# A change to a kernel

A Trainium2 kernel in raw Bass. Each change is traced through the code before it is run; then its result is given, and at the end why.

## The inputs

From the reference program:

~~~python
kernel_name = 'mk_xattn_ffn_d1_seqx_r4_d366f7'
~~~

The reference program's inputs, by name, type and shape:

~~~text
x: float32 [2, 1024, 256]
ctx_1024: float32 [2, 77, 256]
L0_xattn_ln_m_g: float32 [256]
L0_xattn_ln_m_b: float32 [256]
L0_xattn_ln_l_g: float32 [256]
L0_xattn_ln_l_b: float32 [256]
L0_xattn_Wq: float32 [256, 1024]
L0_xattn_Wkv: float32 [256, 2048]
L0_xattn_Wout: float32 [1024, 256]
L0_ffn_group_centroids: float32 [8, 256]
L0_ffn_expert_centroids: float32 [32, 256]
L0_ffn_bias: float32 [32]
L0_ffn_wg: float32 [32, 256, 512]
L0_ffn_wu: float32 [32, 256, 512]
L0_ffn_wd: float32 [32, 512, 256]
L0_ffn_sg: float32 [256, 512]
L0_ffn_su: float32 [256, 512]
L0_ffn_sd: float32 [512, 256]
~~~

## The kernel

This version passes the check below. Parts that the changes do not touch are left out, as marked.

~~~python
from contextlib import ExitStack
import concourse.bass as bass
from concourse import mybir
F32 = mybir.dt.float32
F32R = mybir.dt.float32r
I32 = mybir.dt.int32
U32 = mybir.dt.uint32
ALU = mybir.AluOpType
ACT = mybir.ActivationFunctionType
AX = mybir.AxisListType
P = 128
class Chain:
    def __init__(self, eng, sem):
        self.eng, self.sem, self.n = eng, sem, 0
    def done(self, ins):
        self.n += 1
        ins.then_inc(self.sem, 1)
    def wait(self):
        self.eng.wait_ge(self.sem, self.n)
QUADS = 4
KEY_TILES = 9
PROJECT = [("k", 0), ("k", 1), ("q", 0), ("q", 1), ("k", 2)]
def attention_plan():
    def projections(b, before=None):
        events = []
        for n, (kind, i) in enumerate(PROJECT):
            events.append((kind, b, i))
            if before is not None:
                events += [("av", before, part) for part in ((0, 1), (2, 3), (4, 5), (6,), (7, 8))[n]]
        q0 = b * QUADS
        events += [("v", b, 0), ("max", q0, 0), ("v", b, 1), ("max", q0, 1)]
        if before is not None:
            events.append(("norm", before))
        events += [("v", b, 2), ("max", q0, 2), ("max", q0, 3)]
        if before == 2 * QUADS - 1:
            events += [("out", before, 0), ("out", before, 1)]
        return events
    loop = []
    for b in range(2):
        q0 = b * QUADS
        if b:
            loop += [(ev, 0) for ev in projections(b, q0 - 1)]
        loop.append((("row", q0), 0))
        for q in range(q0, q0 + QUADS):
            for kt in range(KEY_TILES):
                loop.append((("st", q, kt), 0))
                if q > q0:
                    loop.append((("av", q - 1, kt), 0))
                if q + 1 < q0 + QUADS:
                    if kt in (0, 1, 3, 5):
                        loop.append((("max", q + 1, (0, 1, 3, 5).index(kt)), 0))
                    if kt == 7:
                        loop.append((("row", q + 1), 0))
                if kt == 0 and q >= q0 + 2:
                    loop.append((("norm", q - 2), 0))
                if q == q0 + 3 and kt in (4, 6):
                    loop.append((("out", q - 2, kt // 2 - 2), 0))
                if q == q0 and b and kt in (4, 6):
                    loop.append((("out", q - 1, kt // 2 - 2), 0))
                if q == 7 and kt == 6:
                    loop.append((("w", 0), 1))
        loop.append((("norm", q0 + 2), 0))
    last = 2 * QUADS - 1
    loop += [(ev, 0 if ev[1] == last else 1) for ev in projections(0, last)]
    before = [("w", 0)] + projections(0)
    ring = [ev for ev in before if ev[0] in ("k", "q", "v")] + [("out", last, 0), ("out", last, 1)]
    ring += [ev for ev, ahead in loop if ev[0] in ("k", "q", "v", "row", "out") and ev not in ring]
    return [(ev, 0) for ev in before], loop, ring
def xattn_moe(nc, x, ctx_in, ln_m_g, ln_m_b, ln_l_g, ln_l_b, Wq, Wkv, Wout, group_c, expert_c, e_bias,
              wg, wu, wd, sg, su, sd, out):
    B, S, D = x.shape
    CT = ctx_in.shape[1]
    INNER = Wq.shape[1]
    DH = 64
    H = INNER // DH
    HP = H // 2
    DT = D // P
    QT_N = S // P
    NT = B * QT_N
    NTOK = B * S
    KEYS = S + CT
    KT_N = QT_N + 1
    G, E = group_c.shape[0], expert_c.shape[0]
    TOPG, TOPK = G // 2, 4
    PER_G = E // G
    HID = wg.shape[2]
    HT = HID // P
    CAP = max(1, int(NTOK / E * TOPK * 1.25))
    CTL = -(-CAP // P)
    CROWS = -(-CAP // CTL)
    CAP_TILES = [(c, min(CROWS, CAP - c)) for c in range(0, CAP, CROWS)]
    SLOTS = E * CAP
    ROWS = NTOK + CAP
    EPS = 1e-5
    GE = G + E
    JOBS_A = B * DT * 2 + DT
    BEFORE, LOOP, RING = attention_plan()
    LAST = [item for item in LOOP if item[1] == 0]
    JOBS_HP = len(RING)
    J_CEN = JOBS_A + 8
    J_HT = JOBS_A + HP * JOBS_HP + 2
    assert DT == 2 and KT_N == KEY_TILES
    J_SHARED = J_HT + NT // 4 * DT
    J_EXPERT = J_SHARED + NT
    assert JOBS_A % 2 == JOBS_HP % 2 == J_SHARED % 2 == J_EXPERT % 2 == 0
    NCHUNK = NTOK // 512
    HI_HP = 10
    WPIECES = 4
    tbl = nc.dram_tensor("slot_table", [SLOTS + NTOK * TOPK, 2], I32, kind="Internal").ap()
    hrows = nc.dram_tensor("h_rows", [ROWS, D], F32, kind="Internal").ap()
    acc = nc.dram_tensor("acc_rows", [ROWS, D], F32, kind="Internal").ap()
    with ExitStack() as stack:
        def sb(name, shape, dt=F32):
            return stack.enter_context(nc.sbuf_tensor(name, shape, dt))
        def sem(name):
            return stack.enter_context(nc.semaphore(name))
# ... lines 117 to 122 left out
        W = DT * HID
        R_KV, R_REST = 2 * DT * B * KEYS, 6 * W + 2 * HT * 512
        arena_r = sb("arena_r", [P, R_KV + R_REST], F32R)
        arena = sb("arena", [P, max(6 * W + 4 * CTL * D + 4 * D + 4 * 512, 2 * KT_N * (512 + P) + DT * 3 * P + 2 * 512)])
        def carver(mem, start=0):
            at = [start]
            def carve(words, pattern=None, **dims):
                at[0] += words
                part = mem[:, at[0] - words:at[0]]
                return part.rearrange(pattern, **dims) if pattern else part
            return carve
# ... lines 134 to 149 left out
        hid_hi, hid_lo = (carve(HT * 512, "p (k n) -> p k n", k=HT) for _ in range(2))
# ... lines 151 to 156 left out
        def gate_up(w, i):
            return w[:, i * W:(i + 1) * W].rearrange("p (k n) -> p k n", k=DT)
        def down_of(w):
            return w[:, 2 * W:3 * W].rearrange("p (k n) -> p k n", k=HT)
# ... lines 161 to 167 left out
        ident = sb("ident", [P, P])
# ... lines 169 to 175 left out
        cen = sb("cen", [GE, D])
        cstat = sb("cstat", [GE, 4])
        cT = sb("cT", [P, DT, GE])
# ... lines 179 to 193 left out
        before = sb("before", [P, NT, E])
# ... lines 195 to 197 left out
        slot = sb("slot", [P, NT, TOPK], I32)
# ... lines 199 to 201 left out
        ROWK = [slice(0, DH), slice(DH, P)]
        OTHER = [slice(DH, P), slice(0, DH)]
        MROW = [slice(DH, DH + 4), slice(0, 4)]
# ... lines 205 to 207 left out
        ps_m = stack.enter_context(nc.psum_tensor("ps_m", [P, 3, 512], F32))
        ps_st = stack.enter_context(nc.psum_tensor("ps_st", [P, 2, 512], F32))
        ps_o = stack.enter_context(nc.psum_tensor("ps_o", [P, 512], F32))
        ps_t = [stack.enter_context(nc.psum_tensor(f"ps_t{i}", [P, 512], F32)) for i in range(2)]
        scores_m = ps_m[:, :, :].rearrange("p a n -> p (a n)")
        ey_bank = (ps_o, ps_m[:, 2, :])
# ... lines 214 to 226 left out
        z_ready = sem("z_ready")
        job_ready = [sem(f"job_ready{i}") for i in range(2)]
        job_free = [sem(f"job_free{i}") for i in range(2)]
# ... lines 230 to 261 left out
        hid_done = sem("hid_done")
# ... lines 263 to 271 left out
        ey_ready = sem("ey_ready")
        ysb_ready = sem("ysb_ready")
        ysb_free = sem("ysb_free")
        add_out = sem("add_out")
        final_out = sem("final_out")
        def job_of(ev, last=False):
            j = JOBS_A + RING.index(ev)
            if ev[:2] == ("out", 2 * QUADS - 1):
                j += JOBS_HP - (8 if last else 0)
            return j
        def bank_free(eng, j, more=0):
            eng.wait_ge(job_free[j % 2], j // 2 + 1 + more)
        def job_done(eng, j, more=0):
            eng.wait_ge(job_free[j % 2], j // 2 + 2 + more)
        def job_filled(eng, j, more=0):
            eng.wait_ge(job_ready[j % 2], j // 2 + 1 + more)
        block = stack.enter_context(nc.Block())
# ... lines 289 to 306 left out
            def load_pair(hp):
                for i, (w, col) in enumerate(((Wq, 0), (Wkv, 0), (Wkv, INNER))):
                    sp.dma_start(w_hp[:, :, i, :],
                                 w[:, bass.ds(hp * P + col, P)].rearrange("(k p) n -> p k n", p=P))\
                      .then_inc(w_in, 16)
# ... lines 312 to 315 left out
            def load_weights(slot, gate, up, down):
                for i, w in enumerate((gate, up, down)):
                    sp.dma_start(w_raw[slot][:, i * W:(i + 1) * W].rearrange("p (k n) -> p k n", n=w.shape[-1]),
                                 w).then_inc(ew_in[slot], 16)
            def of_expert(w, e):
                return w[bass.ds(e, 1)].rearrange("o (k p) n -> p (o k) n", p=P)
# ... lines 322 to 336 left out
            def load_ids(dst, e, done):
                sp.dma_start(dst[0:CROWS, 0:CTL - 1, :],
                             tbl[bass.ds(e * CAP, (CTL - 1) * CROWS), :].rearrange("(c p) w -> p c w", p=CROWS))\
                  .then_inc(done, 16)
                lo, rows = CAP_TILES[-1]
                sp.dma_start(dst[0:rows, CTL - 1, :], tbl[bass.ds(e * CAP + lo, rows), :]).then_inc(done, 16)
            def feed(par, turn, weights):
                e = turn * 2 + par
                sp.wait_ge(job_ready[1], (J_EXPERT // 2 - 2 + 1) + e)
                load_ids(ids_g[:, par], e, idg_in[par])
                if weights:
                    sp.wait_ge(w_lo_done, e * WPIECES)
                    load_weights((par + 1) % 2, *(of_expert(w, e) for w in (wg, wu, wd)))
                sp.wait_ge(ysb_free, e + 1)
                load_ids(ids_s[:, par], e, ids_in[par])
# ... lines 352 to 360 left out
        def _(pool):
# ... lines 362 to 393 left out
                seq.wait()
            pool.sem_inc(pair_consts, 1)
            pool.sem_inc(ysb_free, 2)
            def attend(events, pair):
                for ev, ahead in events:
                    hp = pair + ahead
                    if ev[0] == "k" and ev[2] == 2:
                        b = ev[1]
                        pool.wait_ge(pair_hi, hp * HI_HP + (b + 1) * 5)
                        pool.sem_inc(pool_step, 1)
                        for h in range(2):
                            pool.dma_start(k2[h][ROWK[h], 0:KEYS], k1[h][ROWK[h], 0:KEYS])\
                                .then_inc(copies_in[b], 16)
                            pool.dma_start(q1[h][OTHER[h], :], q1[h][ROWK[h], :]).then_inc(copies_in[b], 16)
                    if ev[0] == "norm":
                        own = ROWK[ev[1] % 2]
                        pool.wait_ge(rinv_ready, hp * 8 + ev[1] + 1)
                        pool.tensor_tensor(oT[own, :], oT[own, :], rinv[own, :], ALU.mult).then_inc(o_normed, 1)
            attend(BEFORE, 0)
            with pool.Fori(0, HP - 1) as hp:
                attend(LOOP, hp)
            attend(LAST, HP - 1)
            pool.wait_ge(init_out, 48)
            pool.wait_ge(slots_ready, 1)
            for t in range(NT):
# ... lines 419 to 422 left out
            def gather(par, turn):
                pool.wait_ge(hrows_out, 16 * (NT // 4))
                pool.wait_ge(idg_in[par], turn * 32 + 32)
                pool.sem_inc(pool_step, 1)
                for c, (_, rows) in enumerate(CAP_TILES):
                    pool.indirect_dma_start(
                        out=xg[par][0:rows, c, :], out_offset=None, in_=hrows[:, :],
                        in_offset=bass.IndirectOffsetOnAxis(ap=ids_g[0:rows, par, c, 0:1].bitcast(U32), axis=0))\
                        .then_inc(rows_in[par], 16)
# ... lines 432 to 454 left out
        def _(pe):
# ... lines 456 to 478 left out
            def product(ps, pairs):
                for n, (a, m) in enumerate(pairs):
                    mm = pe.matmul(ps, a, m, start=(n == 0), stop=(n == len(pairs) - 1))
                return mm
            def split_pairs(a_hi, a_lo, m_hi, m_lo):
                return [(a_hi, m_hi), (a_hi, m_lo), (a_lo, m_hi)]
            pe.wait_ge(kv_split, B * DT)
            pe.wait_ge(pair_consts, 1)
            pe.wait_ge(ones_ready, 1)
            pe.wait_ge(wout_in, 16)
            def attend(events, pair, last=False):
                for ev, ahead in events:
                    kind, a = ev[0], ev[1]
                    hp = pair + ahead
                    more = hp * (JOBS_HP // 2)
                    if ev in RING:
                        jn = job_of(ev, last)
                        bank = ps_t[jn % 2]
                        bank_free(pe, jn, more)
                    if kind in "kq":
# ... lines 499 to 546 left out
                    if kind == "av":
                        kt = ev[2]
                        if kt == 0:
                            pe.wait_ge(o_free, hp * 8 + a + 1)
                            job_done(pe, job_of(("v", a // QUADS, 1)), more)
                            job_done(pe, job_of(("v", a // QUADS, 2)), more)
                        pe.wait_ge(exp_done, hp * 72 + a * KT_N + kt + 1 + 2)
                        rows = P if kt < QT_N else CT
                        mm = pe.matmul(ps_o[:, :], vals[0:rows, kt, a % 2, :], probsT[0:rows, a % 2, kt, :],
                                       start=(kt == 0), stop=(kt == KT_N - 1))
                        if kt == KT_N - 1:
                            mm.then_inc(o_ready, 1)
                    if kind == "out":
                        pe.wait_ge(o_normed, hp * 8 + a + 1)
                        for i in range(2):
                            c = (ev[2] * 2 + i) * P
                            mm = pe.matmul(bank[:, i * D:(i + 1) * D], oT[:, c:c + P],
                                           wout_sb[:, bass.ds(hp, 1), :].rearrange("p o n -> p (o n)"),
                                           start=True, stop=True)
                        mm.then_inc(job_ready[jn % 2], 1)
            pe.wait_ge(w_in, 48)
            attend(BEFORE, 0)
            pe.wait_ge(z_ready, B + 2)
            for k in range(DT):
                j = J_CEN + k
                bank_free(pe, j)
                pe.transpose(ps_t[j % 2][:, 0:GE], cen[:, k * P:(k + 1) * P], ident[0:GE, 0:GE])\
                  .then_inc(job_ready[j % 2], 1)
            with pe.Fori(0, HP - 1) as hp:
                attend(LOOP, hp)
            attend(LAST, HP - 1, last=True)
            j = J_HT
            def turn_h(g):
                nonlocal j
                pe.wait_ge(h_ready, g + 1)
                for k in range(DT):
                    bank_free(pe, j)
                    for i in range(4):
                        mm = pe.transpose(ps_t[j % 2][:, i * P:(i + 1) * P],
                                          h_sb[:, g * 4 + i, k * P:(k + 1) * P], ident[:, :])
                    mm.then_inc(job_ready[j % 2], 1)
                    j += 1
# ... lines 589 to 604 left out
            def up(slot, width, x_hi, x_lo, g0):
                for ht in range(HT):
                    pe.wait_ge(gu_free, g0 + ht + 1)
                    c = slice(ht * P, (ht + 1) * P)
                    for i, bank in enumerate((ps_m, ps_st)):
                        w_h, w_l = gate_up(ws_hi[slot], i), gate_up(ws_lo[slot], i)
                        mm = product(bank[:, ht % 2, 0:width],
                                     [p for k in range(DT)
                                      for p in split_pairs(w_h[:, k, c], w_l[:, k, c], x_hi(k), x_lo(k))])
                    mm.then_inc(gu_ready, 1)
            def down_pairs(slot, lo, rows):
                d_h, d_l = down_of(ws_hi[slot]), down_of(ws_lo[slot])
                return [p for k in range(HT)
                        for p in split_pairs(hid_hi[:, k, lo:lo + rows], hid_lo[:, k, lo:lo + rows],
                                             d_h[:, k, :], d_l[:, k, :])]
            pe.wait_ge(w_lo_done, WPIECES)
            with pe.Fori(0, NCHUNK) as c:
                up(0, 512, lambda k: hT_hi[:, k, bass.ds(c * 512, 512)],
                   lambda k: hT_lo[:, k, bass.ds(c * 512, 512)], c * HT)
                for i in range(4):
                    jj = J_SHARED + i
                    bank_free(pe, jj, c * 2)
                    if i == 0:
                        pe.wait_ge(hid_done, c * HT + HT + 2)
                    product(ps_t[jj % 2][:, 0:D], down_pairs(0, i * P, P)).then_inc(job_ready[jj % 2], 1)
            def turn_rows(par, turn):
                pe.wait_ge(rows_in[par], turn * (16 * CTL) + 16 * CTL)
                for k in range(DT):
                    jj = J_EXPERT + par * DT + k
                    bank_free(pe, jj, turn * DT)
                    for c, (lo, rows) in enumerate(CAP_TILES):
                        mm = pe.transpose(ps_t[jj % 2][:, lo:lo + rows], xg[par][0:rows, c, k * P:(k + 1) * P],
                                          ident[0:rows, 0:rows])
                    mm.then_inc(job_ready[jj % 2], 1)
            def expert_up(par, turn):
                e = turn * 2 + par
                pe.wait_ge(w_lo_done, e * WPIECES + 2 * WPIECES)
                for k in range(DT):
                    job_done(pe, J_EXPERT + par * DT + k, turn * DT)
                up((par + 1) % 2, CAP, lambda k: xe_hi[:, k, :], lambda k: xe_lo[:, k, :],
                   NCHUNK * HT + turn * (2 * HT) + par * HT)
            def expert_down(par, turn):
                y0 = turn * (2 * CTL) + par * CTL
                pe.wait_ge(hid_done, NCHUNK * HT + turn * (2 * HT) + par * HT + HT + 2)
                for c, (lo, rows) in enumerate(CAP_TILES):
                    pe.wait_ge(ysb_ready, y0 + c + 1)
                    product(ey_bank[(par * CTL + c) % 2][0:rows, 0:D], down_pairs((par + 1) % 2, lo, rows))\
                        .then_inc(ey_ready, 1)
            turn_rows(0, 0)
            with pe.Fori(0, E // 2 - 1) as i:
                expert_up(0, i)
# ... lines 656 to 667 left out
        def _(dve):
# ... lines 669 to 677 left out
            def spread(src, sts, lo, n, rows=P):
                for t in range(n):
                    seq.done(dve.bn_stats(sts[0:rows, t, :], src[0:rows, t, :]))
                seq.wait()
                for t in range(n):
                    ins = dve.bn_aggr(mv[0:rows, lo + t, :], sts[0:rows, t, :])
                    seq.done(ins)
                seq.wait()
            def normed(dst, src, lo, n, rows=P):
                seq.done(dve.reciprocal(rstd[0:rows, lo:lo + n], std[0:rows, lo:lo + n]))
                seq.wait()
                for t in range(n):
                    seq.done(dve.tensor_scalar(dst[0:rows, t, :], src[0:rows, t, :], mv[0:rows, lo + t, 0:1],
                                               rstd[0:rows, lo + t:lo + t + 1], ALU.subtract, ALU.mult))
                seq.wait()
# ... lines 693 to 745 left out
            seq.done(dve.memset(vals[:, :, :, :], 1.0))
            seq.wait()
            dve.sem_inc(ones_ready, 1)
            def attend(events, pair, last=False):
                for ev, ahead in events:
                    kind, a = ev[0], ev[1]
                    hp = pair + ahead
                    more = hp * (JOBS_HP // 2)
                    if ev in RING:
                        jn = job_of(ev, last)
                        bank, free = ps_t[jn % 2], job_free[jn % 2]
                    if kind == "w":
                        dve.wait_ge(w_hi_ready, hp + 1)
                        dve.tensor_tensor(w_lo[:, :, :, :], w_hp[:, :, 0:2, :], w_hi[:, :, :, :].bitcast(F32),
                                          ALU.subtract).then_inc(w_split, 1)
                    if kind in "kq":
                        lo, w = ((0, 512), (512, 512), (S, CT))[ev[2]]
                        dve.wait_ge(pair_hi, hp * HI_HP + a * 5 + PROJECT.index((kind, ev[2])) + 1)
                        for h in range(2):
                            if kind == "k":
                                ins = dve.tensor_tensor(k1[h][OTHER[h], lo:lo + w], bank[ROWK[h], 0:w],
                                                        k1[h][ROWK[h], lo:lo + w].bitcast(F32), ALU.subtract)
                            else:
                                ins = dve.scalar_tensor_tensor(q2[h][ROWK[h], lo:lo + w], bank[ROWK[h], 0:w],
                                                               DH ** -0.5, q1[h][ROWK[h], lo:lo + w].bitcast(F32),
                                                               ALU.mult, ALU.subtract)
                        ins.then_inc(free, 1)
                    if kind == "max":
                        dve.wait_ge(max_ready, hp * 32 + a * 4 + ev[2] + 1)
                        c = MROW[a % 2].start + ev[2]
                        dve.tensor_reduce(neg[a % 2][:, c:c + 1], scores_m[:, 0:KEYS], AX.X, ALU.max, negate=True)\
                           .then_inc(max_done, 1)
                    if kind == "row":
                        r = MROW[a % 2]
                        c = a % QUADS // 2 * 512
                        job_filled(dve, jn, more)
                        dve.tensor_tensor(q2[a % 2][r, c:c + 512], bank[r, :],
                                          mask4[r, :, :].rearrange("p a n -> p (a n)"), ALU.mult).then_inc(free, 1)
                    if kind == "norm":
                        own = ROWK[a % 2]
                        dve.wait_ge(o_free, hp * 8 + a + 2)
                        dve.reciprocal(rinv[own, :], rinv[own, :]).then_inc(rinv_ready, 1)
                    if kind == "out":
                        t = a // QUADS * QT_N + a % QUADS // 2 * 4 + ev[2] * 2
                        job_filled(dve, jn, more)
                        dve.tensor_tensor(x_sb[:, t:t + 2, :], x_sb[:, t:t + 2, :],
                                          bank[:, :].rearrange("p (t n) -> p t n", t=2), ALU.add).then_inc(free, 1)
            attend(BEFORE, 0)
            for k in range(DT):
                jj = J_CEN + k
                job_filled(dve, jj)
                dve.tensor_copy(cT[:, k, :], ps_t[jj % 2][:, 0:GE]).then_inc(job_free[jj % 2], 1)
            with dve.Fori(0, HP - 1) as hp:
                attend(LOOP, hp)
            attend(LAST, HP - 1, last=True)
            def weights_lo(slot, idx, piece):
                c = slice(piece * 3 * W // WPIECES, (piece + 1) * 3 * W // WPIECES)
                dve.wait_ge(w_hi_done, idx + 1)
                dve.tensor_tensor(ws_lo[slot][:, c], w_raw[slot][:, c], ws_hi[slot][:, c].bitcast(F32),
                                  ALU.subtract).then_inc(w_lo_done, 1)
# ... lines 806 to 839 left out
            def top4(src, width):
                for t in range(NT):
                    seq.done(dve.max(top8[:, t, :], src[:, t, 0:width]))
                seq.wait()
                for t in range(NT):
                    seq.done(dve.max_index(top8i[:, t, :], top8[:, t, :], src[:, t, 0:width]))
                seq.wait()
                seq.done(dve.tensor_copy(topf[:, :, :], top8i[:, :, 0:TOPK]))
                seq.wait()
            def hot(dst, width):
                seq.done(dve.tensor_tensor(dst, topf[:, :, :].unsqueeze(3).broadcast_to([P, NT, TOPK, width]),
                                           iota_e[:, 0:width].unsqueeze(1).unsqueeze(1)
                                           .broadcast_to([P, NT, TOPK, width]), ALU.is_equal))
                seq.wait()
# ... lines 854 to 910 left out
            def hidden(g0, width, between=None):
                def low(ht):
                    dve.wait_ge(hid_hi_done, g0 + ht + 1)
                    dve.tensor_tensor(hid_lo[:, ht, 0:width], hid32[ht % 2][:, 0:width],
                                      hid_hi[:, ht, 0:width].bitcast(F32), ALU.subtract).then_inc(hid_done, 1)
                for ht in range(HT):
                    dve.wait_ge(hid_done, g0 + ht + 1)
                    dve.wait_ge(silu_done, g0 + ht + 1)
                    dve.tensor_tensor(hid32[ht % 2][:, 0:width], silu[ht % 2][:, 0:width],
                                      ps_st[:, ht % 2, 0:width], ALU.mult).then_inc(gu_free, 1)
                    if ht:
                        low(ht - 1)
                    if between:
                        between(ht)
                low(HT - 1)
# ... lines 926 to 936 left out
            def rows_lo(par, turn):
                for k in range(DT):
                    jn = J_EXPERT + par * DT + k
                    dve.wait_ge(xe_hi_done, turn * (2 * DT) + par * DT + k + 1)
                    dve.tensor_tensor(xe_lo[:, k, :], ps_t[jn % 2][:, 0:CAP], xe_hi[:, k, :].bitcast(F32),
                                      ALU.subtract).then_inc(job_free[jn % 2], 1)
            def expert(par, turn, more=True):
                n = turn * (2 * WPIECES) + (par + 2) * WPIECES
                hidden(NCHUNK * HT + turn * (2 * HT) + par * HT, CAP,
                       (lambda ht: weights_lo(par, n + ht, ht)) if more else None)
                if more:
                    rows_lo((par + 1) % 2, turn + par)
            for piece in range(WPIECES):
                weights_lo(1, WPIECES + piece, piece)
            rows_lo(0, 0)
            with dve.Fori(0, E // 2 - 1) as i:
# ... lines 953 to 957 left out
        def _(act):
            act.sem_inc(ysb_ready, 2)
            act.wait_ge(consts, 2)
            def root(n, lo, cnt, rows=P):
                act.wait_ge(var_ready, n)
                act.activation(std[0:rows, lo:lo + cnt], mv[0:rows, lo:lo + cnt, 1], ACT.Sqrt, bias=eps[0:rows, :])\
                   .then_inc(std_ready, 1)
# ... lines 965 to 977 left out
                    act.activation(kvT_hi[:, k, c], kvT[:, k, c], ACT.Copy).then_inc(kv_hi, 1)
            act.preload_act_table(ACT.Exp)
            act.sem_inc(exp_done, 2)
            def attend(events, pair, last=False):
                for ev, ahead in events:
                    kind, a = ev[0], ev[1]
                    hp = pair + ahead
                    if kind == "w":
                        act.wait_ge(w_in, hp * 48 + 48)
                        act.activation(w_hi[:, :, :, :], w_hp[:, :, 0:2, :], ACT.Copy).then_inc(w_hi_ready, 1)
                    if kind in "kq":
                        jn = job_of(ev, last)
                        lo, w = ((0, 512), (512, 512), (S, CT))[ev[2]]
                        job_filled(act, jn, hp * (JOBS_HP // 2))
                        for h in range(2):
                            ins = act.activation((k1 if kind == "k" else q1)[h][ROWK[h], lo:lo + w],
                                                 ps_t[jn % 2][ROWK[h], 0:w],
                                                 ACT.Copy, scale=1.0 if kind == "k" else DH ** -0.5)
                        ins.then_inc(pair_hi, 1)
                    if kind == "v":
                        t, n = ((0, 4), (4, 4), (8, 1))[ev[2]]
                        rows = P if t < QT_N else CT
                        jn = job_of(ev, last)
                        job_filled(act, jn, hp * (JOBS_HP // 2))
                        for h in range(2):
                            ins = act.activation(vals[0:rows, t:t + n, h, ROWK[h]],
                                                 ps_t[jn % 2][0:rows, 0:n * P]
                                                 .rearrange("p (t h d) -> p h t d", t=n, h=2)[:, h], ACT.Copy)
                        ins.then_inc(job_free[jn % 2], 1)
                    if kind == "av" and ev[2] == KT_N - 1:
                        own, sums = ROWK[a % 2], OTHER[a % 2]
                        act.wait_ge(o_ready, hp * 8 + a + 1)
                        act.activation(oT[own, :], ps_o[own, :], ACT.Copy)
                        act.activation(rinv[own, :], ps_o[sums, :], ACT.Copy).then_inc(o_free, 1)
                    if kind == "out" and ev[2] == 1:
                        job_filled(act, job_of(ev, last), hp * (JOBS_HP // 2))
                    if kind == "st":
                        n = a * KT_N + ev[2]
                        rows = P if ev[2] < QT_N else CT
                        act.wait_ge(st_ready, hp * 72 + n + 1)
                        act.activation(probsT[0:rows, a % 2, ev[2], :], ps_st[0:rows, n % 2, :], ACT.Exp)\
                           .then_inc(exp_done, 1)
            attend(BEFORE, 0)
            with act.Fori(0, HP - 1) as hp:
                attend(LOOP, hp)
            attend(LAST, HP - 1, last=True)
            jj = J_HT
            for g in range(NT // 4):
                root(roots + g + 1, g * 4, 4)
# ... lines 1027 to 1037 left out
            def weights_hi(slot, piece):
                c = slice(piece * 3 * W // WPIECES, (piece + 1) * 3 * W // WPIECES)
                act.activation(ws_hi[slot][:, c], w_raw[slot][:, c], ACT.Copy).then_inc(w_hi_done, 1)
# ... lines 1041 to 1047 left out
            def activate(g0, width, between=None):
                def high(ht):
                    act.wait_ge(gu_free, g0 + ht + 2 + 1)
                    act.activation(hid_hi[:, ht, 0:width], hid32[ht % 2][:, 0:width], ACT.Copy)\
                       .then_inc(hid_hi_done, 1)
                for ht in range(HT):
                    act.wait_ge(gu_ready, g0 + ht + 1)
                    act.activation(silu[ht % 2][:, 0:width], ps_m[:, ht % 2, 0:width], ACT.Silu)\
                       .then_inc(silu_done, 1)
                    if ht:
                        high(ht - 1)
                    if between:
                        between(ht)
                high(HT - 1)
            with act.Fori(0, NCHUNK) as c:
                activate(c * HT, 512)
            def rows_hi(par, turn):
                for k in range(DT):
                    jn = J_EXPERT + par * DT + k
                    job_filled(act, jn, turn * DT)
                    act.activation(xe_hi[:, k, :], ps_t[jn % 2][:, 0:CAP], ACT.Copy).then_inc(xe_hi_done, 1)
            def expert(par, turn, more=True):
                if more:
                    act.wait_ge(ew_in[par], turn * 48 + (96 if par == 0 else 96))
                activate(NCHUNK * HT + turn * (2 * HT) + par * HT, CAP,
                         (lambda ht: weights_hi(par, ht)) if more else None)
                if more:
                    rows_hi((par + 1) % 2, turn + par)
                y0 = turn * (2 * CTL) + par * CTL
                act.wait_ge(ids_in[par], turn * 32 + 32)
                for c, (_, rows) in enumerate(CAP_TILES):
                    act.wait_ge(ey_ready, y0 + c + 1)
                    act.activation(y_sb[par][0:rows, c, :], ey_bank[(par * CTL + c) % 2][0:rows, 0:D], ACT.Copy,
                                   scale=ids_s[0:rows, par, c, 1:2].bitcast(F32)).then_inc(ysb_ready, 1)
# ... lines 1082 to 1092 left out
_INS = ['x', 'ctx_1024', 'L0_xattn_ln_m_g', 'L0_xattn_ln_m_b', 'L0_xattn_ln_l_g', 'L0_xattn_ln_l_b', 'L0_xattn_Wq',
        'L0_xattn_Wkv', 'L0_xattn_Wout', 'L0_ffn_group_centroids', 'L0_ffn_expert_centroids', 'L0_ffn_bias',
        'L0_ffn_wg', 'L0_ffn_wu', 'L0_ffn_wd', 'L0_ffn_sg', 'L0_ffn_su', 'L0_ffn_sd']
def kernel(**inputs):
# ... lines 1097 to 1102 left out
    for name in _INS:
        a = _np.ascontiguousarray(inputs[name])
        arrays[f"in_{name}_dram"] = a
        args.append(nc.dram_tensor(f"in_{name}_dram", a.shape, _mybir.dt.from_np(a.dtype), kind="ExternalInput").ap())
    out = nc.dram_tensor("out_0_dram", inputs['x'].shape, F32, kind="ExternalOutput").ap()
# ... lines 1108 to 1111 left out
~~~

## The check

Each version is built for the chip and then run in the instruction-level simulator with its race detector on. The run must end, and the outputs must be finite and agree with the reference within bounds. A version can fail by a data race, a semaphore race, a deadlock, NaN or inf, wrong values, a read of memory that it has not written, or a refusal by the build. The simulator fills memory that was never written with NaN and refuses most reads of bytes that still belong to an earlier tile.

## Change 1, to the kernel above

~~~diff
--- before.py
+++ after.py
@@ -21,51 +21,44 @@
 KEY_TILES = 9
 PROJECT = [("k", 0), ("k", 1), ("q", 0), ("q", 1), ("k", 2)]
 def attention_plan():
-    def projections(b, before=None):
-        events = []
+    last = 2 * QUADS - 1
+    def batch(b, before):
+        def old(*ev):
+            return ev, int(b == 0)
+        avs = [old("av", before, part) for part in range(KEY_TILES)]
+        events = avs[0:2]
         for n, (kind, i) in enumerate(PROJECT):
-            events.append((kind, b, i))
-            if before is not None:
-                events += [("av", before, part) for part in ((0, 1), (2, 3), (4, 5), (6,), (7, 8))[n]]
+            events += [((kind, b, i), 0)] + avs[2 + n * 2:4 + n * 2]
         q0 = b * QUADS
-        events += [("v", b, 0), ("max", q0, 0), ("v", b, 1), ("max", q0, 1)]
-        if before is not None:
-            events.append(("norm", before))
-        events += [("v", b, 2), ("max", q0, 2), ("max", q0, 3)]
-        if before == 2 * QUADS - 1:
-            events += [("out", before, 0), ("out", before, 1)]
-        return events
-    loop = []
-    for b in range(2):
-        q0 = b * QUADS
-        if b:
-            loop += [(ev, 0) for ev in projections(b, q0 - 1)]
-        loop.append((("row", q0), 0))
+        for i in range(3):
+            events += [(("v", b, i), 0), (("max", q0, i), 0)]
+        events += [(("max", q0, 3), 0), (("row", q0), 0)]
         for q in range(q0, q0 + QUADS):
             for kt in range(KEY_TILES):
-                loop.append((("st", q, kt), 0))
+                events.append((("st", q, kt), 0))
                 if q > q0:
-                    loop.append((("av", q - 1, kt), 0))
+                    events.append((("av", q - 1, kt), 0))
                 if q + 1 < q0 + QUADS:
                     if kt in (0, 1, 3, 5):
-                        loop.append((("max", q + 1, (0, 1, 3, 5).index(kt)), 0))
+                        events.append((("max", q + 1, (0, 1, 3, 5).index(kt)), 0))
                     if kt == 7:
-                        loop.append((("row", q + 1), 0))
-                if kt == 0 and q >= q0 + 2:
-                    loop.append((("norm", q - 2), 0))
+                        events.append((("row", q + 1), 0))
+                if (q, kt) == (q0, 2):
+                    events.append(old("norm", before - 1))
+                if (q, kt) == (q0 + 1, 0):
+                    events.append(old("norm", before))
+                if q == q0 + 1 and kt in (4, 6):
+                    events.append(old("out", before, kt // 2 - 2))
+                if q >= q0 + 2 and kt == 0:
+                    events.append((("norm", q - 2), 0))
                 if q == q0 + 3 and kt in (4, 6):
-                    loop.append((("out", q - 2, kt // 2 - 2), 0))
-                if q == q0 and b and kt in (4, 6):
-                    loop.append((("out", q - 1, kt // 2 - 2), 0))
-                if q == 7 and kt == 6:
-                    loop.append((("w", 0), 1))
-        loop.append((("norm", q0 + 2), 0))
-    last = 2 * QUADS - 1
-    loop += [(ev, 0 if ev[1] == last else 1) for ev in projections(0, last)]
-    before = [("w", 0)] + projections(0)
-    ring = [ev for ev in before if ev[0] in ("k", "q", "v")] + [("out", last, 0), ("out", last, 1)]
-    ring += [ev for ev, ahead in loop if ev[0] in ("k", "q", "v", "row", "out") and ev not in ring]
-    return [(ev, 0) for ev in before], loop, ring
+                    events.append((("out", q - 2, kt // 2 - 2), 0))
+        return events
+    pair = [(("w", 0), 0)] + batch(0, last) + batch(1, QUADS - 1)
+    first = [(("cen", ev[2]) if back else ev, 0) for ev, back in pair if not back or ev[0] == "out"]
+    end = [(("av", last, part), 0) for part in range(KEY_TILES)]
+    end += [(("norm", last - 1), 0), (("norm", last), 0), (("out", last, 0), 0), (("out", last, 1), 0)]
+    return first, pair, end, [ev for ev, back in pair if ev[0] in ("k", "q", "v", "row", "out")]
 def xattn_moe(nc, x, ctx_in, ln_m_g, ln_m_b, ln_l_g, ln_l_b, Wq, Wkv, Wout, group_c, expert_c, e_bias,
               wg, wu, wd, sg, su, sd, out):
     B, S, D = x.shape
@@ -94,10 +87,8 @@
     EPS = 1e-5
     GE = G + E
     JOBS_A = B * DT * 2 + DT
-    BEFORE, LOOP, RING = attention_plan()
-    LAST = [item for item in LOOP if item[1] == 0]
+    FIRST, PAIR, END, RING = attention_plan()
     JOBS_HP = len(RING)
-    J_CEN = JOBS_A + 8
     J_HT = JOBS_A + HP * JOBS_HP + 2
     assert DT == 2 and KT_N == KEY_TILES
     J_SHARED = J_HT + NT // 4 * DT
@@ -274,11 +265,10 @@
         ysb_free = sem("ysb_free")
         add_out = sem("add_out")
         final_out = sem("final_out")
-        def job_of(ev, last=False):
-            j = JOBS_A + RING.index(ev)
-            if ev[:2] == ("out", 2 * QUADS - 1):
-                j += JOBS_HP - (8 if last else 0)
-            return j
+        def job_of(ev, end=False):
+            if ev[0] == "cen":
+                ev = ("out", 2 * QUADS - 1, ev[1])
+            return JOBS_A + (ev[2] if end else RING.index(ev))
         def bank_free(eng, j, more=0):
             eng.wait_ge(job_free[j % 2], j // 2 + 1 + more)
         def job_done(eng, j, more=0):
@@ -394,9 +384,9 @@
                 seq.wait()
             pool.sem_inc(pair_consts, 1)
             pool.sem_inc(ysb_free, 2)
-            def attend(events, pair):
-                for ev, ahead in events:
-                    hp = pair + ahead
+            def attend(events, pair, end=False):
+                for ev, back in events:
+                    hp = pair - back
                     if ev[0] == "k" and ev[2] == 2:
                         b = ev[1]
                         pool.wait_ge(pair_hi, hp * HI_HP + (b + 1) * 5)
@@ -409,10 +399,10 @@
                         own = ROWK[ev[1] % 2]
                         pool.wait_ge(rinv_ready, hp * 8 + ev[1] + 1)
                         pool.tensor_tensor(oT[own, :], oT[own, :], rinv[own, :], ALU.mult).then_inc(o_normed, 1)
-            attend(BEFORE, 0)
-            with pool.Fori(0, HP - 1) as hp:
-                attend(LOOP, hp)
-            attend(LAST, HP - 1)
+            attend(FIRST, 0)
+            with pool.Fori(1, HP) as hp:
+                attend(PAIR, hp)
+            attend(END, HP - 1, end=True)
             pool.wait_ge(init_out, 48)
             pool.wait_ge(slots_ready, 1)
             for t in range(NT):
@@ -486,13 +476,13 @@
             pe.wait_ge(pair_consts, 1)
             pe.wait_ge(ones_ready, 1)
             pe.wait_ge(wout_in, 16)
-            def attend(events, pair, last=False):
-                for ev, ahead in events:
+            def attend(events, pair, end=False):
+                for ev, back in events:
                     kind, a = ev[0], ev[1]
-                    hp = pair + ahead
-                    more = hp * (JOBS_HP // 2)
-                    if ev in RING:
-                        jn = job_of(ev, last)
+                    hp = pair - back
+                    more = (pair + end) * (JOBS_HP // 2)
+                    if kind == "cen" or ev in RING:
+                        jn = job_of(ev, end)
                         bank = ps_t[jn % 2]
                         bank_free(pe, jn, more)
                     if kind in "kq":
@@ -556,6 +546,10 @@
                                        start=(kt == 0), stop=(kt == KT_N - 1))
                         if kt == KT_N - 1:
                             mm.then_inc(o_ready, 1)
+                    if kind == "cen":
+                        pe.wait_ge(z_ready, B + 2)
+                        pe.transpose(bank[:, 0:GE], cen[:, a * P:(a + 1) * P], ident[0:GE, 0:GE])\
+                          .then_inc(job_ready[jn % 2], 1)
                     if kind == "out":
                         pe.wait_ge(o_normed, hp * 8 + a + 1)
                         for i in range(2):
@@ -565,16 +559,10 @@
                                            start=True, stop=True)
                         mm.then_inc(job_ready[jn % 2], 1)
             pe.wait_ge(w_in, 48)
-            attend(BEFORE, 0)
-            pe.wait_ge(z_ready, B + 2)
-            for k in range(DT):
-                j = J_CEN + k
-                bank_free(pe, j)
-                pe.transpose(ps_t[j % 2][:, 0:GE], cen[:, k * P:(k + 1) * P], ident[0:GE, 0:GE])\
-                  .then_inc(job_ready[j % 2], 1)
-            with pe.Fori(0, HP - 1) as hp:
-                attend(LOOP, hp)
-            attend(LAST, HP - 1, last=True)
+            attend(FIRST, 0)
+            with pe.Fori(1, HP) as hp:
+                attend(PAIR, hp)
+            attend(END, HP - 1, end=True)
             j = J_HT
             def turn_h(g):
                 nonlocal j
@@ -612,21 +600,28 @@
                                      [p for k in range(DT)
                                       for p in split_pairs(w_h[:, k, c], w_l[:, k, c], x_hi(k), x_lo(k))])
                     mm.then_inc(gu_ready, 1)
-            def down_pairs(slot, lo, rows):
+            def down(slot, tiles, banks, g0, claim, done):
                 d_h, d_l = down_of(ws_hi[slot]), down_of(ws_lo[slot])
-                return [p for k in range(HT)
-                        for p in split_pairs(hid_hi[:, k, lo:lo + rows], hid_lo[:, k, lo:lo + rows],
-                                             d_h[:, k, :], d_l[:, k, :])]
+                begun = (0, 1)
+                order = [(k, c) for c in begun for k in range(HT - 1)] + [(HT - 1, c) for c in begun]
+                order += [(k, c) for c in range(2, len(tiles)) for k in range(HT)]
+                for k, c in order:
+                    lo, rows = tiles[c]
+                    if k == 0:
+                        claim(c)
+                    if c == 0:
+                        pe.wait_ge(hid_done, g0 + k + 1 + 2)
+                    for n, (a, m) in enumerate(split_pairs(hid_hi[:, k, lo:lo + rows], hid_lo[:, k, lo:lo + rows],
+                                                           d_h[:, k, :], d_l[:, k, :])):
+                        mm = pe.matmul(banks[c], a, m, start=(k == 0 and n == 0), stop=(k == HT - 1 and n == 2))
+                    if k == HT - 1:
+                        mm.then_inc(done[c], 1)
             pe.wait_ge(w_lo_done, WPIECES)
             with pe.Fori(0, NCHUNK) as c:
                 up(0, 512, lambda k: hT_hi[:, k, bass.ds(c * 512, 512)],
                    lambda k: hT_lo[:, k, bass.ds(c * 512, 512)], c * HT)
-                for i in range(4):
-                    jj = J_SHARED + i
-                    bank_free(pe, jj, c * 2)
-                    if i == 0:
-                        pe.wait_ge(hid_done, c * HT + HT + 2)
-                    product(ps_t[jj % 2][:, 0:D], down_pairs(0, i * P, P)).then_inc(job_ready[jj % 2], 1)
+                down(0, [(i * P, P) for i in range(4)], [ps_t[i % 2][:, 0:D] for i in range(4)], c * HT,
+                     lambda i: bank_free(pe, J_SHARED + i, c * 2), [job_ready[i % 2] for i in range(4)])
             def turn_rows(par, turn):
                 pe.wait_ge(rows_in[par], turn * (16 * CTL) + 16 * CTL)
                 for k in range(DT):
@@ -645,11 +640,10 @@
                    NCHUNK * HT + turn * (2 * HT) + par * HT)
             def expert_down(par, turn):
                 y0 = turn * (2 * CTL) + par * CTL
-                pe.wait_ge(hid_done, NCHUNK * HT + turn * (2 * HT) + par * HT + HT + 2)
-                for c, (lo, rows) in enumerate(CAP_TILES):
-                    pe.wait_ge(ysb_ready, y0 + c + 1)
-                    product(ey_bank[(par * CTL + c) % 2][0:rows, 0:D], down_pairs((par + 1) % 2, lo, rows))\
-                        .then_inc(ey_ready, 1)
+                down((par + 1) % 2, CAP_TILES,
+                     [ey_bank[(par * CTL + c) % 2][0:rows, 0:D] for c, (_, rows) in enumerate(CAP_TILES)],
+                     NCHUNK * HT + turn * (2 * HT) + par * HT,
+                     lambda c: pe.wait_ge(ysb_ready, y0 + c + 1), [ey_ready] * CTL)
             turn_rows(0, 0)
             with pe.Fori(0, E // 2 - 1) as i:
                 expert_up(0, i)
@@ -746,13 +740,13 @@
             seq.done(dve.memset(vals[:, :, :, :], 1.0))
             seq.wait()
             dve.sem_inc(ones_ready, 1)
-            def attend(events, pair, last=False):
-                for ev, ahead in events:
+            def attend(events, pair, end=False):
+                for ev, back in events:
                     kind, a = ev[0], ev[1]
-                    hp = pair + ahead
-                    more = hp * (JOBS_HP // 2)
-                    if ev in RING:
-                        jn = job_of(ev, last)
+                    hp = pair - back
+                    more = (pair + end) * (JOBS_HP // 2)
+                    if kind == "cen" or ev in RING:
+                        jn = job_of(ev, end)
                         bank, free = ps_t[jn % 2], job_free[jn % 2]
                     if kind == "w":
                         dve.wait_ge(w_hi_ready, hp + 1)
@@ -785,19 +779,18 @@
                         own = ROWK[a % 2]
                         dve.wait_ge(o_free, hp * 8 + a + 2)
                         dve.reciprocal(rinv[own, :], rinv[own, :]).then_inc(rinv_ready, 1)
+                    if kind == "cen":
+                        job_filled(dve, jn, more)
+                        dve.tensor_copy(cT[:, a, :], bank[:, 0:GE]).then_inc(free, 1)
                     if kind == "out":
                         t = a // QUADS * QT_N + a % QUADS // 2 * 4 + ev[2] * 2
                         job_filled(dve, jn, more)
                         dve.tensor_tensor(x_sb[:, t:t + 2, :], x_sb[:, t:t + 2, :],
                                           bank[:, :].rearrange("p (t n) -> p t n", t=2), ALU.add).then_inc(free, 1)
-            attend(BEFORE, 0)
-            for k in range(DT):
-                jj = J_CEN + k
-                job_filled(dve, jj)
-                dve.tensor_copy(cT[:, k, :], ps_t[jj % 2][:, 0:GE]).then_inc(job_free[jj % 2], 1)
-            with dve.Fori(0, HP - 1) as hp:
-                attend(LOOP, hp)
-            attend(LAST, HP - 1, last=True)
+            attend(FIRST, 0)
+            with dve.Fori(1, HP) as hp:
+                attend(PAIR, hp)
+            attend(END, HP - 1, end=True)
             def weights_lo(slot, idx, piece):
                 c = slice(piece * 3 * W // WPIECES, (piece + 1) * 3 * W // WPIECES)
                 dve.wait_ge(w_hi_done, idx + 1)
@@ -943,9 +936,11 @@
             def expert(par, turn, more=True):
                 n = turn * (2 * WPIECES) + (par + 2) * WPIECES
                 hidden(NCHUNK * HT + turn * (2 * HT) + par * HT, CAP,
-                       (lambda ht: weights_lo(par, n + ht, ht)) if more else None)
+                       (lambda ht: ht < 2 and weights_lo(par, n + ht, ht)) if more else None)
                 if more:
                     rows_lo((par + 1) % 2, turn + par)
+                    for piece in range(2, WPIECES):
+                        weights_lo(par, n + piece, piece)
             for piece in range(WPIECES):
                 weights_lo(1, WPIECES + piece, piece)
             rows_lo(0, 0)
@@ -978,17 +973,18 @@
                     act.activation(kvT_hi[:, k, c], kvT[:, k, c], ACT.Copy).then_inc(kv_hi, 1)
             act.preload_act_table(ACT.Exp)
             act.sem_inc(exp_done, 2)
-            def attend(events, pair, last=False):
-                for ev, ahead in events:
+            def attend(events, pair, end=False):
+                for ev, back in events:
                     kind, a = ev[0], ev[1]
-                    hp = pair + ahead
+                    hp = pair - back
+                    more = (pair + end) * (JOBS_HP // 2)
                     if kind == "w":
                         act.wait_ge(w_in, hp * 48 + 48)
                         act.activation(w_hi[:, :, :, :], w_hp[:, :, 0:2, :], ACT.Copy).then_inc(w_hi_ready, 1)
                     if kind in "kq":
-                        jn = job_of(ev, last)
+                        jn = job_of(ev, end)
                         lo, w = ((0, 512), (512, 512), (S, CT))[ev[2]]
-                        job_filled(act, jn, hp * (JOBS_HP // 2))
+                        job_filled(act, jn, more)
                         for h in range(2):
                             ins = act.activation((k1 if kind == "k" else q1)[h][ROWK[h], lo:lo + w],
                                                  ps_t[jn % 2][ROWK[h], 0:w],
@@ -997,8 +993,8 @@
                     if kind == "v":
                         t, n = ((0, 4), (4, 4), (8, 1))[ev[2]]
                         rows = P if t < QT_N else CT
-                        jn = job_of(ev, last)
-                        job_filled(act, jn, hp * (JOBS_HP // 2))
+                        jn = job_of(ev, end)
+                        job_filled(act, jn, more)
                         for h in range(2):
                             ins = act.activation(vals[0:rows, t:t + n, h, ROWK[h]],
                                                  ps_t[jn % 2][0:rows, 0:n * P]
@@ -1010,17 +1006,17 @@
                         act.activation(oT[own, :], ps_o[own, :], ACT.Copy)
                         act.activation(rinv[own, :], ps_o[sums, :], ACT.Copy).then_inc(o_free, 1)
                     if kind == "out" and ev[2] == 1:
-                        job_filled(act, job_of(ev, last), hp * (JOBS_HP // 2))
+                        job_filled(act, job_of(ev, end), more)
                     if kind == "st":
                         n = a * KT_N + ev[2]
                         rows = P if ev[2] < QT_N else CT
                         act.wait_ge(st_ready, hp * 72 + n + 1)
                         act.activation(probsT[0:rows, a % 2, ev[2], :], ps_st[0:rows, n % 2, :], ACT.Exp)\
                            .then_inc(exp_done, 1)
-            attend(BEFORE, 0)
-            with act.Fori(0, HP - 1) as hp:
-                attend(LOOP, hp)
-            attend(LAST, HP - 1, last=True)
+            attend(FIRST, 0)
+            with act.Fori(1, HP) as hp:
+                attend(PAIR, hp)
+            attend(END, HP - 1, end=True)
             jj = J_HT
             for g in range(NT // 4):
                 root(roots + g + 1, g * 4, 4)
@@ -1070,9 +1066,11 @@
                 if more:
                     act.wait_ge(ew_in[par], turn * 48 + (96 if par == 0 else 96))
                 activate(NCHUNK * HT + turn * (2 * HT) + par * HT, CAP,
-                         (lambda ht: weights_hi(par, ht)) if more else None)
+                         (lambda ht: ht < 2 and weights_hi(par, ht)) if more else None)
                 if more:
                     rows_hi((par + 1) % 2, turn + par)
+                    for piece in range(2, WPIECES):
+                        weights_hi(par, piece)
                 y0 = turn * (2 * CTL) + par * CTL
                 act.wait_ge(ids_in[par], turn * 32 + 32)
                 for c, (_, rows) in enumerate(CAP_TILES):
~~~

### Trace

**Step 1. The hunks, in order.**
- `attention_plan`: now yields `first, pair, end` and a ring. Events carry `back` (work of the previous pair) where they carried `ahead`. `av`, `norm` and `out` of quad 7 move into the next pair's batch 0.
- Constants: `BEFORE/LOOP/LAST` become `FIRST/PAIR/END`, and `J_CEN` goes.
- `job_of`: `cen` takes the slot of `("out", 7, a)`; `end` uses `JOBS_A + ev[2]`.
- Pool `attend`: `hp = pair - back`; the loop becomes `Fori(1, HP)`. Touches `oT`, `rinv`, `o_normed`.
- PE `attend`: `more = (pair + end) * (JOBS_HP // 2)`, plus a `cen` transpose into `ps_t`.
- PE `down`: replaces `down_pairs`, with two accumulation groups open at once; touches `hid_done`, `job_ready`, `ey_ready`.
- DVE `attend`: same `more`, plus the `cen` copy into `cT`. DVE `expert`: weight pieces 2 and 3 go after `rows_lo`.
- ACT `attend`: same `more`. ACT `expert`: pieces 2 and 3 go after `rows_hi`.

**Step 2. The ring by hand.** `batch(0, 7)` gives k0 k1 q0 q1 k2 = 0..4, v0..v2 = 5..7, row 0 = 8, row 1 = 9, out(7,0) = 10, out(7,1) = 11, row 2 = 12, row 3 = 13, out(1,·) = 14, 15. `batch(1, 3)` gives k/q 16..20, v(1,0) = 21, v(1,1) = 22, v(1,2) = 23, row 4 = 24, row 5 = 25, out(3,·) = 26, 27, row 6 = 28, row 7 = 29, out(5,·) = 30, 31. `JOBS_HP` is 32, so `more` steps by 16 per parity. The old ring also held 16 k/q/v, 8 row and 8 out events. The total agrees.

**Step 3. FIRST and `cen`.** Does pair 0 leave a hole in the ring? Its two out(7) slots become `cen` 0 and 1 at ring positions 10 and 11. PE executes `bank_free`, waits `z_ready`, then increments `job_ready`; DVE executes `job_filled` and increments `free`. Both slots are filled and freed once. The transpose has `cen` and `ident` as SBUF operands and writes PSUM, and DVE copies to SBUF, which is legal. `"cen" in "kq"` is false. Pair 0 uses 32 jobs, closed by `if not back or ev[0] == "out"`.

**Step 4. END's out jobs.** `job_of` gives `JOBS_A + 0/1`, and `more` is `(HP - 1 + 1) * 16`. The jobs are therefore `JOBS_A + 32*HP` and the next one; `J_HT` is two past the first. For `out`, adding `end` is right.

**Step 5. Which other lines use `more` on PE?** The `av` lines are printed and untouched:
`job_done(pe, job_of(("v", a // QUADS, 1)), more)` and the same for `("v", ..., 2)`.
They check that the values of that quad's batch were copied into `vals`. In the old code `more` was `hp * (JOBS_HP // 2)` with the event's own `hp`, so it named the pair owning the quad. Now `more` comes from `pair`, and `av` of quad 7 in `batch(0, last)` has `back = 1`. Does the job named still belong to the old pair?

With `pair = 1`, `a = 7`: `hp = 0`, `more = 16`, `a // QUADS = 1`. The jobs are ring 22 and 23 with 16 added per parity, that is `JOBS_A + 54` and `JOBS_A + 55`. Those are v(1,1) and v(1,2) of pair 1. The intended jobs were `JOBS_A + 22` and `JOBS_A + 23`, of pair 0.

**Step 6. Can that wait be met?** `job_done` of job j waits for `j // 2 + 2`, the same value `bank_free` asks for job j + 2. So for j = `JOBS_A + 54` it asks what job `JOBS_A + 56` asks, namely completion of job 54 on that bank.

PE's position matters. `pair` starts with `w`, then `avs[0:2]`, before k0 of batch 0. At `av(7, 0)` of trip 1, PE has issued jobs only up to `JOBS_A + 31`. Even when all are freed, the even bank's count is the value satisfying `bank_free` of `JOBS_A + 32`, `JOBS_A // 2 + 17`. The wait needs `JOBS_A // 2 + 11 + 2 + 16`, or `JOBS_A // 2 + 29`. It is 12 short.

The missing increments come from ACT (`v`, `then_inc(job_free[...])`) and DVE (`kq`, `row`, `out`), each after a `job_filled` or a semaphore following it. Those need PE's `job_ready` increments for jobs 32 onward, and PE issues them only after this wait in its own stream. Nothing else printed increments `job_free`; its starting tokens are left out, but a 12-job surplus would defeat every `bank_free`. The cycle is PE waiting on a job PE has yet to issue.

**Step 7. Other engines around that wait.** ACT reaches `av(7, 8)` and waits `o_ready >= 8`, which that PE group supplies; DVE, past `w`, stops at k0 on `pair_hi`. Neither can feed the bank counters. Data arrival cannot shorten the wait.

**Step 8. Does the loop trip happen?** `Fori(1, HP)` runs trip 1 when HP is at least 2. END executes `av(7, 0)` with `end` true: `more = HP * 16` names v(1,1) of a pair that never exists, and PE's later jobs stand behind the wait. Both paths stop.

**Step 9. Could something else be met earlier, in FIRST?** In batch 1, `av(3)` has `back = 0`, `more = 0`, naming jobs 6 and 7 of pair 0, already issued: closed. `norm(2)` now comes at (4, 2), after `av(3)`. ACT overwrites even rows of `oT` and `rinv` at `av(4, 8)` in quad 5, after its `job_filled` for `out(3, 1)`, which follows `o_normed` for quads 2 and 3: closed. `v` of batch 1 overwrites `vals` only after ACT has passed `o_ready` for quad 3: closed. PE's `st` lines are left out and unchanged.

**Step 10. `down` and the weight pieces.** Groups c = 0 and c = 1 are in different banks (`ps_t[0]`/`ps_t[1]`, or `ps_o`/`ps_m[:, 2]`). The Trainium skill's PSUM page confines a first matmul's clearing to its own bank, so neither group loses its sum. `hid_done >= g0 + k + 3` matches one `low` increment per k plus the offset of 2. ACT and DVE move pieces 2 and 3 consistently, and PE still waits `w_lo_done`. No fault there, and the run does not reach it.

**Step 11. Weighing.** The one fault is certain on every schedule: PE's first `av` of quad 7 uses the current pair's `more` for the previous pair's value jobs. Pair 0 completes its stages up to that point, then PE stops for ever with ACT, DVE and Pool behind it. The forecast is a deadlock.

Verdict before the run: it deadlocks (chance of passing: 3 in 100).

### Result

The version deadlocked.

~~~text
DeadlockException: Deadlock detected!
simulate(): machine quiescent with 11 timeline(s) still parked — deadlock:
  Core 0: ACT waits for PE, PE waits for DVE, DVE waits for ACT.
  The program has branches, so an instruction said to be still to come may never run.
  Core 0: ACT is stuck at I-4633 (Activation, kernel.py:989): job_ready0 (Sem114) is 21 and must be >= 22. PE I-1479 (Matmult, kernel.py:471) would add 1, but comes 12 instructions after I-1457, where PE is stuck; 26 more instructions would add to it.
  Core 0: PE is stuck at I-1457 (EventSemaphore, just before kernel.py:545): job_free0 (Sem116) is 22 and must be >= 34. DVE I-3565 (TensorTensor, kernel.py:760) would add 1, but comes 1 instruction after I-3564, where DVE is stuck; 26 more instructions would add to it.
  Core 0: DVE is stuck at I-3564 (TensorTensor, kernel.py:760): pair_hi (Sem121) is 10 and must be >= 11. ACT I-4634 (Activation, kernel.py:989) would add 1, but comes 1 in
~~~

## Trying a fix

Steps 5 and 6 found it. PE's wait for job_free0 to reach 34 is JOBS_A // 2 + 29 with JOBS_A = 10, and the count 22 is JOBS_A // 2 + 17. ACT's job_ready0 22 and DVE's pair_hi 11 belong to k0, still behind PE.

~~~diff
--- before.py
+++ after.py
@@ -539,6 +539,6 @@
                         if kt == 0:
                             pe.wait_ge(o_free, hp * 8 + a + 1)
-                            job_done(pe, job_of(("v", a // QUADS, 1)), more)
-                            job_done(pe, job_of(("v", a // QUADS, 2)), more)
+                            job_done(pe, job_of(("v", a // QUADS, 1)), hp * (JOBS_HP // 2))
+                            job_done(pe, job_of(("v", a // QUADS, 2)), hp * (JOBS_HP // 2))
                         pe.wait_ge(exp_done, hp * 72 + a * KT_N + kt + 1 + 2)
                         rows = P if kt < QT_N else CT
~~~

With hp the two waits name v(1,1) and v(1,2) of the pair that owns quad 7, in PAIR and in END; for other quads hp equals pair and nothing changes. In trip 1 the first threshold becomes 18, and 22 meets it. The printed out and cen jobs rightly keep more. The remaining risk is a fault behind the deadlock: the left-out waits of SP and PE under the new ring order, or the interleaved groups in down. Chance of passing: 86 in 100.

The patched version passed the check.

The pass confirms that the two redirected waits release PE and that no other fault of the change shows in the simulator; the patched version was not run on a chip. The patch cures the fault: PE waits for the jobs whose copies filled `vals` and keeps the new overlap, giving up nothing. The printed code shows no other place to mend. The new `down` order and the moved weight pieces passed along with it, but no run tested them alone.

## Why change 1 failed

A wait on finished work takes the index of the pair that did it. Before the change `more = hp * (JOBS_HP // 2)` used the event's own `hp`, which protected both `av` waits. `more = (pair + end) * (JOBS_HP // 2)` suits jobs issued in the current trip, and moving quad 7 into the next pair's trip parted the two.

By the code, each engine runs its own stream, so a chip would hang at the same wait (not run).

The trace in hindsight. The forecast was right, decided by steps 5 and 6.

Step 7 is false in "ACT reaches `av(7, 8)` and waits `o_ready >= 8`". The order is av 0 and 1, k0, av 2 and 3, k1, av 4 and 5, q0, av 6 and 7, q1, av 8, and ACT acts on `av` only at part 8. It therefore stops earlier, at k0's `job_filled`. The DVE half of step 7 is right.

Step 6 is false in "Nothing else printed increments `job_free`": DVE's `cen` copy and `rows_lo` do too. That does not touch the forecast, because both `cen` jobs belong to FIRST and are already counted, and `rows_lo` comes after `attend` in DVE's own stream.

Step 6's starting-token doubt is settled by the printed count, and step 8's by the message, since END has no k0 for ACT and DVE to stop at. Steps 9 and 10 lean partly on left-out lines; the patched version shows no failure there in the simulator.

To carry over. When software pipelining makes a loop trip carry work of the previous pair, recompute every wait that shares a redefined offset: one about already finished work needs the owner's index, one about a job issued now needs the current trip's.
